# A change to a kernel

A Trainium2 kernel in raw Bass. Each change is traced through the code before it is run; then its result is given, and at the end why.

## The inputs

From the reference program:

~~~python
kernel_name = 'mk_cond_seq_d2_seqx_r4_4821d2'
~~~

The reference program's inputs, by name, type and shape:

~~~text
x: float32 [8, 512, 256]
cond_256: float32 [8, 64]
L0_cond_norm_w: float32 [256, 64]
L0_cond_up_w: float32 [2048, 256]
L0_cond_down_w: float32 [256, 1024]
L1_cond_attn_gamma_w: float32 [256, 64]
L1_cond_attn_beta_w: float32 [256, 64]
L1_cond_W_q: float32 [256, 256]
L1_cond_W_k: float32 [256, 256]
L1_cond_W_v: float32 [256, 256]
L1_cond_W_o: float32 [256, 256]
L1_cond_attn_alpha_w: float32 [256, 64]
L1_cond_ffn_gamma_w: float32 [256, 64]
L1_cond_ffn_beta_w: float32 [256, 64]
L1_cond_gate_w: float32 [1024, 256]
L1_cond_hidden_w: float32 [1024, 256]
L1_cond_out_w: float32 [256, 1024]
L1_cond_out_b: float32 [256]
L1_cond_ffn_alpha_w: float32 [256, 64]
~~~

## The kernel

This version passes the check below. Parts that the changes do not touch are left out, as marked.

~~~python
import concourse.bass as bass
from concourse import mybir
from contextlib import ExitStack
def cond_seq_kernel(nc, x_tok, xT, condT, vec_wT, up_wT, down_wT, wqT, wkT, wvT, woT, gate_wT, hidden_wT,
                    out_wT, out_b, out):
    f32 = mybir.dt.float32
    f32r = mybir.dt.float32r
    bf16 = mybir.dt.bfloat16
    ALU = mybir.AluOpType
    ACT = mybir.ActivationFunctionType
    AX = mybir.AxisListType
    P = 128
    B = condT.shape[1]
    C = condT.shape[0]
    D = vec_wT.shape[2]
    KD = D // P
    S = xT.shape[0] * P // B
# ... lines 18 to 20 left out
    NH = gate_wT.shape[1] // P
    HD = 16
    G = 4
    J = 4
    GP = G // 2
# ... lines 26 to 29 left out
    PARTS = ((0, 0), (0, 1), (1, 0))
    ROWS = 3 * HD
    SROWS = ROWS + 2
    ctx = ExitStack()
    with ctx:
        def sb(stack, name, shape, dt=f32, side="left"):
            return stack.enter_context(nc.sbuf_tensor(name, shape, dt, side=side))
        def sem(name):
            return ctx.enter_context(nc.semaphore(name))
# ... lines 39 to 43 left out
        single = [ctx.enter_context(nc.psum_tensor(f"bank{i}", [P, W], f32)) for i in range(6)]
        raw_pair = ctx.enter_context(nc.psum_tensor("raw_pair", [P, 2, W], f32))
        psum = [s[:] for s in single] + [raw_pair[:, half, :] for half in range(2)]
# ... lines 47 to 51 left out
        gate_w = [sb(ctx, f"gate_w{i}", [P, KD, NH * P], f32r) for i in range(2)]
        hidden_w = [sb(ctx, f"hidden_w{i}", [P, KD, NH * P], f32r) for i in range(2)]
        out_w = [sb(ctx, f"out_w{i}", [P, NH, D], f32r) for i in range(2)]
# ... lines 55 to 76 left out
        rowmax = sb(ctx, "rowmax", [P, J * T])
        shift = sb(ctx, "shift", [P, 2 * J * T], f32r)
        shift_rows = sb(ctx, "shift_rows", [P, 2 * J * T])
# ... lines 80 to 84 left out
        out_st = up_st[:, 1, :].rearrange("p (k n) -> p k n", k=NH)
# ... lines 86 to 106 left out
        late = [(q_st, wq, wqT), (k_st, wk, wkT), (v_st, wv, wvT), (o_st, wo, woT),
                (hidden_st, hidden_w, hidden_wT), (out_st, out_w, out_wT), (gate_st, gate_w, gate_wT)]
        WO = 3
        CHUNKS = [slice(FF, FF + W), slice(0, W), slice(FF + W, FF + 2 * W), slice(W, 2 * W)]
# ... lines 111 to 149 left out
        pair_full = [sem("bank_a_full"), sem("bank_b_full")]
        pair_free = [sem("bank_a_free"), sem("bank_b_free")]
        q_in_high = sem("q_in_high")
        q_in_low = sem("q_in_low")
        f_in_high = sem("f_in_high")
        f_in_copied = sem("f_in_copied")
        f_in_low = sem("f_in_low")
        qk_high = sem("qk_high")
        stacked = [sem(f"stacked{m}") for m in range(2)]
        raw_full = sem("raw_full")
        raw_read = sem("raw_read")
        raw_one_full = sem("raw_one_full")
        raw_one_read = sem("raw_one_read")
        shift_high = sem("shift_high")
# ... lines 164 to 169 stand in the diff
        o_read = sem("o_read")
        norm_steps = sem("norm_steps")
        on_done = sem("on_done")
        on_high = sem("on_high")
        on_low = sem("on_low")
        x2_done = [sem(f"x2_done{m}") for m in range(2)]
        square3_done = sem("square3_done")
# ... lines 177 to 183 left out
        prod_low = sem("prod_low")
# ... lines 185 to 194 left out
        CREDIT2 = {pair_free[0]: 1, pair_free[1]: 1, raw_read: 1, exp_done: 1, pv_done: 2, o_read: 1, on_low: 1,
                   shift_loaded: 1, prod_low: 1, q_in_low: 1, f_in_low: 2,
                   x2_done[0]: 1, x2_done[1]: 1, y_done: 2, y_stored[0]: 1, y_stored[1]: 1}
        def credited(s, value):
            return value + CREDIT1.get(s, CREDIT2.get(s, 0))
# ... lines 200 to 223 left out
        gate_bank = psum[0:2]
        val_bank = psum[2:4]
        down_bank = psum[5]
        xn_bank = psum[4]
# ... lines 228 to 350 left out
        def pe_tile(pe, n):
            def up(j, part, bank, col, free, full):
# ... lines 353 to 356 left out
                steps = [(a, w, k) for k in range(KD) for a, w in PARTS]
                for i, (a, w, k) in enumerate(steps):
                    last = nc.tensor.matmul(bank[j][:], xs_part[a][:, m % 2, k, :],
                                            up_w[w][:, k, col + j * W:col + (j + 1) * W],
                                            start=(i == 0), stop=(i == len(steps) - 1))
# ... lines 362 to 383 left out
        def dve_tile(dve, n):
# ... lines 385 to 392 left out
            def gate(j):
# ... lines 394 to 401 left out
            if live(n, UP):
                gate(0)
# ... lines 404 to 409 left out
            if live(n, UP):
                m = n - UP
                gate(1)
# ... lines 413 to 446 left out
        def load_late_sp(sp, numbers):
            for n in numbers:
                dst, _, src = late[n]
# ... lines 450 to 470 left out
        def late_high_act(act, i):
            n, part = PIECES[i]
            src, dst, _ = late[n]
            act.wait_ge(weight_loaded[n], 2 * J * 16 if n == WO else 16)
            nc.scalar.activation(piece(dst[0], part), piece(src, part), ACT.Copy).then_inc(high_done, 1)
        def late_low_pool(pool, i):
            n, part = PIECES[i]
            src, dst, _ = late[n]
# ... lines 479 to 484 left out
        def xf_of(c):
            return (xa_part, xf_part)[(c + 1) % 2]
# ... lines 487 to 502 left out
        def constants_pool(pool):
            for s, value in list(CREDIT1.items()) + list(CREDIT2.items()):
# ... lines 505 to 511 left out
        def vector_pe(v, k):
            return nc.tensor.matmul(psum[7][:, (v * KD + k) * B:(v * KD + k + 1) * B],
# ... lines 514 to 519 left out
        def vectors_pe(pe):
# ... lines 521 to 526 left out
            for v in range(2):
                last = nc.tensor.matmul(psum[6][0:B, v * D:(v + 1) * D], cond_sb[:], vec_w[:, 5 + v, :],
                                        start=True, stop=True)
            last.then_inc(vectors_done, 1)
        def mean_pe(pe):
            pe.wait_ge(consts_ready, 4)
            pe.wait_ge(down_steps, 1)
            nc.tensor.matmul(psum[5][:, 0:1], ones[:], absum[:], start=True, stop=True).then_inc(mean_summed, 1)
        def vectors_view():
            return psum[7][:, 0:5 * KD * B].rearrange("p (v b) -> p b v", b=B)
# ... lines 537 to 544 left out
        def alphas_dve(dve):
            dve.wait_ge(vectors_done, 3)
            dve.wait_ge(small_loaded, 16 * 2)
            nc.vector.tensor_copy(alpha_sb[:, 0:2, :], psum[6][0:B, :].rearrange("b (a n) -> b a n", a=2)) \
# ... lines 549 to 561 left out
        def down_mean_dve(dve):
            dve.wait_ge(mean_summed, 1)
            nc.vector.tensor_scalar(mean[:], psum[5][:, 0:1], 1.0 / (FF * D), 1e-5, ALU.mult, ALU.max) \
# ... lines 565 to 578 left out
        def phase1_program(eng, tile_step, before):
            for n in range(STEPS):
                before(eng, n)
# ... lines 582 to 587 left out
        HALF_BANK = (psum[3], psum[2])
# ... lines 589 to 592 left out
        def before_sp(sp, n):
            if n == 0:
                load_up_sp(sp, (0,))
            elif n == 1:
                load_up_sp(sp, (1, 2, 3))
            elif n == 2:
                load_down_sp(sp)
                load_late_sp(sp, (0, 1, 2, 3))
            elif n == 3:
                sp.wait_ge(up_low, len(CHUNKS))
                load_late_sp(sp, (4, 5))
            elif n == T + 2:
                sp.wait_ge(down_steps, 6)
                load_late_sp(sp, (6,))
            elif n == 2 * T:
                store_alphas_sp(sp)
            elif n == XA_AT:
# ... lines 610 to 612 left out
            elif n == XA_NEXT_AT:
# ... lines 614 to 617 left out
            elif n >= B * T:
                shift_part_sp(sp, 0, 0, n - B * T)
            elif 0 <= n - STACK_AT < 4:
                sp.wait_ge(stack_ones, 2)
                for w, half, r in STACK_SP[2 * (n - STACK_AT):2 * (n - STACK_AT) + 2]:
                    sp.wait_ge(pair_free[w], credited(pair_free[w], 1))
                    stack_dma(sp, 0, 0, w, half, r)
        def before_act(act, n):
# ... lines 626 to 628 left out
            elif n == 1:
# ... lines 630 to 637 left out
            for w in range(2):
                if n == QK_AT[w] + 1:
                    act.wait_ge(alpha_stored, 16)
                    qk_act(act, 0, w, 0, psum[6 + w])
# ... lines 642 to 656 left out
        def before_pe(pe, n):
            if n == 0:
                scale_pe(pe)
            for w in range(2):
                if n == QK_AT[w]:
                    pe.wait_ge(par_ready, 2)
                    pe.wait_ge(alpha_done, 3)
                    qk_pe(pe, 0, 0, w, 0, psum[6 + w])
# ... lines 665 to 667 left out
        def drain_fill_pe(pe):
            for i in range(DRAIN_FILL):
                nc.tensor.matmul(psum[0][:], wo[0][:, i % GP, 0:P], wo[1][:, 0:2, :].rearrange("p g n -> p (g n)"),
                                 start=(i == 0), stop=(i == DRAIN_FILL - 1))
        def before_dve(dve, n):
# ... lines 673 to 675 left out
            elif n == 1:
                for i in range(1, len(CHUNKS)):
                    up_low_dve(dve, i)
            elif n == STORE:
                vectors_dve(dve)
                alphas_dve(dve)
            for w in range(2):
                if n == QK_AT[w] + 1:
                    qk_dve(dve, 0, w, 0, psum[6 + w])
# ... lines 685 to 690 left out
        hid = [sb(ctx, f"hid{i}", [P, NH, S], f32r) for i in range(2)]
        v_ext = sb(ctx, "v_ext", [P, T, G * J, HD + 1])
        probs = sb(ctx, "probs", [P, 2 * J, S])
# ... lines 694 to 697 left out
        x2 = sb(ctx, "x2", [P, T, D])
        o_sb = sb(ctx, "o_sb", [P, S])
        o_tok = sb(ctx, "o_tok", [P, S])
        o_pair = sb(ctx, "o_pair", [P, S])
        inv_sum = sb(ctx, "inv_sum", [P, S // 32, 1])
        ss3 = sb(ctx, "ss3", [P, T])
        ms3 = sb(ctx, "ms3", [P, T])
# ... lines 705 to 712 stand in the diff
        RAWS = 2 * T
        AHEAD = RAWS + 3
        HALVES = 2 * G * T
        SHIFTS = 8 * 16
        STACK = 12 * 16
        RESERVED = NH - 2
        def staging(m, w, early=False):
            if m == 0 or early:
                return split[:, 2 + w, :], split[:, 6 + w, :]
            return hid[0][:, RESERVED + w, :], hid[1][:, RESERVED + w, :]
        PROJECTION = [(a, m, k) for k in range(KD) for a, m in PARTS]
        def qk_pe(pe, c, m, w, use, bank=None):
            bank = ab[w] if bank is None else bank
            pe.wait_ge(q_in_low, credited(q_in_low, c + 1))
            pe.wait_ge(pair_free[w], credited(pair_free[w], use))
            weight = (wq, wk)[w]
            for i, (a, wp, k) in enumerate(PROJECTION):
                last = nc.tensor.matmul(bank[:], weight[wp][:, k, m * P:(m + 1) * P], xa_of(c)[a][:, k, :],
                                        start=(i == 0), stop=(i == 5))
            last.then_inc(pair_full[w], 1)
        def qk_act(act, m, w, use, bank=None, early=False):
            bank = ab[w] if bank is None else bank
            act.wait_ge(pair_full[w], use + 1)
            nc.scalar.activation(staging(m, w, early)[0], bank[:], ACT.Copy, scale=SOFTMAX_SCALE if w == 0 else 1.0) \
                .then_inc(qk_high, 1)
        def qk_dve(dve, m, w, n, bank=None, early=False):
            bank = ab[w] if bank is None else bank
            dve.wait_ge(qk_high, n + w + 1)
            high, low = staging(m, w, early)
            nc.vector.scalar_tensor_tensor(low, bank[:], SOFTMAX_SCALE if w == 0 else 1.0, high.bitcast(f32),
                                           ALU.mult, ALU.subtract).then_inc(pair_free[w], 1)
        def stacks_of(b, m):
            if (b, m) == (1, 0):
                return hid[0][:, 2:2 + G, :], hid[1][:, 2:2 + G, :]
            return q_stack[:, G * m:G * (m + 1), :], k_stack[:, G * m:G * (m + 1), :]
        def stack_dma(eng, c, m, w, half, r, early=False):
# ... lines 749 to 752 left out
        def stack_sp(sp, c, m, uses, scores=None, all_rows=False, early=False):
            for w in range(2):
                sp.wait_ge(pair_free[w], credited(pair_free[w], uses[w] + 1))
                if scores is not None:
# ... lines 757 to 760 left out
        def stack_act(act, c, m, half, use, scores=None):
            act.wait_ge(pair_free[1], credited(pair_free[1], use + 1))
            if scores is not None:
# ... lines 764 to 766 left out
        def v_pe(pe, c, m, use):
            pe.wait_ge(q_in_low, credited(q_in_low, c + 1))
            pe.wait_ge(pair_free[m], credited(pair_free[m], use))
            for t in range(HALF):
                tok = (m * HALF + t) * P
                for i, (a, wp, k) in enumerate(PROJECTION):
                    last = nc.tensor.matmul(ab[m][:, t * D:(t + 1) * D], xa_of(c)[a][:, k, tok:tok + P],
                                            wv[wp][:, k, :], start=(i == 0), stop=(i == 5))
            last.then_inc(pair_full[m], 1)
        def v_act(act, c, m, use):
            act.wait_ge(pv_done, credited(pv_done, c * 16))
            act.wait_ge(pair_full[m], use + 1)
            nc.scalar.activation(v_ext[:, m * HALF:(m + 1) * HALF, :, 0:HD],
                                 ab[m][:].rearrange("p (t h d) -> p t h d", t=HALF, d=HD), ACT.Copy) \
                .then_inc(pair_free[m], 1)
        AHEAD_FIRST = AHEAD + 1
        LAST_PAUSE = 5
        def raw_of(b, h, ffn):
# ... lines 785 to 789 left out
            return raw_at(b, h + AHEAD_FIRST) if h < HALVES - (AHEAD_FIRST - AHEAD) else None
        def raw_at(b, n):
            return b + n // (RAWS * G), n % (RAWS * G) // RAWS, n % RAWS
        def raw_pe(pe, b, g, e, half):
            slot, qt = 2 * (g % 2) + e // T, e % T
            q_rows, k_rows = stacks_of(b, g // 2)
# ... lines 796 to 799 left out
            rows = slice(64 * half, 64 * half + ROWS)
            mm = nc.tensor.matmul(raw_pair[:, half, :], q_rows[rows, slot, qt * P:(qt + 1) * P],
                                  k_rows[rows, slot, :], start=True, stop=True)
            if half == 0:
                mm.then_inc(raw_full, 1)
        def raw_half_pe(pe, b, g, e, half, n):
            slot, qt = 2 * (g % 2) + e // T, e % T
            q_rows, k_rows = stacks_of(b, g // 2)
            before = b * (RAWS * G) + RAWS * g + e
# ... lines 809 to 812 left out
            else:
                pe.wait_ge(raw_read, credited(raw_read, before))
            rows = slice(64 * half, 64 * half + ROWS)
            nc.tensor.matmul(raw_pair[:, half, :], q_rows[rows, slot, qt * P:(qt + 1) * P],
                             k_rows[rows, slot, :], start=True, stop=True) \
# ... lines 818 to 826 left out
        def shift_dve(dve, b, g):
            n = J * T
# ... lines 829 to 836 left out
        def shift_dma(eng, b, g, part, i):
            row = ROWS + part
            dst = stacks_of(b, g // 2)[0][row:row + 65:64, 2 * (g % 2):2 * (g % 2) + 2, :].rearrange("h s (q i r) -> h s q i r", q=T, r=32)
            first = 32 * i + J * T * part
            eng.dma_start(dst[:, :, :, i, :].bitcast(f32), shift_rows[first:first + J * T, :]) \
# ... lines 842 to 849 left out
                for i in range((P // 32, second)[part]):
                    shift_dma(sp, b, g, part, i)
        def shift_act(act, b, g):
            act.wait_ge(shift_turned, b * G + (g + 1))
            for i in range(P // 64, P // 32):
                shift_dma(act, b, g, 1, i)
        def score_pe(pe, b, g, kt, j):
# ... lines 857 to 874 stand in the diff
                pe.wait_ge(pair_free[m], credited(pair_free[m], v_use[m] + 1))
            pe.wait_ge(exp_done, credited(exp_done, b * 64 + (16 * g + J * (kt + 1))))
            if kt == 0:
                pe.wait_ge(o_read, credited(o_read, b * G + g))
            for j in range(J):
                last = nc.tensor.matmul(o_bank[32 * j:32 * j + HD + 1, :], v_ext[:, kt, J * g + j, :],
                                        probs[:, (kt % 2) * J + j, :], start=(kt == 0), stop=(kt == T - 1))
# ... lines 882 to 903 left out
        def normalise_act(act, b, gp, wo_use=None):
            act.wait_ge(on_done, b * GP + (gp + 1))
            if wo_use is not None:
                act.wait_ge(pair_free[1], credited(pair_free[1], wo_use + 1))
# ... lines 908 to 912 left out
        def bank_view(m):
            return ab[m][:].rearrange("p (t n) -> p t n", t=HALF)
        def halves(tile, m):
            return tile[:, m * HALF:(m + 1) * HALF, :]
        def by_tiles(tile):
            return tile[:].rearrange("p (t n) -> p t n", t=HALF)
        def wo_pe(pe, c, t, use):
            m = t // HALF
            if t == 0:
                pe.wait_ge(on_low, credited(on_low, c * GP + GP))
            if t % HALF == 0:
                pe.wait_ge(pair_free[m], credited(pair_free[m], use))
            steps = [(a, wp, gp) for gp in range(GP) for a, wp in PARTS]
            for i, (a, wp, gp) in enumerate(steps):
                last = nc.tensor.matmul(ab[m][:, (t % HALF) * D:(t % HALF + 1) * D],
                                        split[:, 4 * a + gp, t * P:(t + 1) * P], wo[wp][:, gp, :],
                                        start=(i == 0), stop=(i == len(steps) - 1))
            if t % HALF == HALF - 1:
                last.then_inc(pair_full[m], 1)
        def wo_dve(dve, c, m, use):
            dve.wait_ge(aalpha_loaded, (c + 1) * 16)
            dve.wait_ge(pair_full[m], use + 1)
            dve.wait_ge(y_done, credited(y_done, 2 * c - 1 + m))
            nc.vector.tensor_tensor(by_tiles(scratch[m]), bank_view(m),
                                    aalpha[:].unsqueeze(1).broadcast_to([P, HALF, D]), ALU.mult) \
                .then_inc(pair_free[m], 1)
        def x2_dve(dve, c, m, use, rows=None):
            dve.wait_ge(x1_loaded, (c + 1) * 16)
            if rows is None:
                dve.wait_ge(y_stored[m], credited(y_stored[m], c * 16))
            dve.wait_ge(pair_free[m], credited(pair_free[m], use + 1))
            nc.vector.tensor_tensor(halves(rows or x2, m), halves(x1_in, m), by_tiles(scratch[m]), ALU.add) \
                .then_inc(x2_done[m], 1)
        def squares_act(act, c, m, rows=None, junk=None):
            act.wait_ge(x2_done[m], credited(x2_done[m], c + 1))
            for t in range(m * HALF, (m + 1) * HALF):
                last = nc.scalar.activation((junk or scratch[m])[:, (t % HALF) * D:(t % HALF + 1) * D], (rows or x2)[:, t, :],
# ... lines 950 to 958 left out
        def scaled_wo_pool(pool, step):
            halves_of = [x_in[:, 2 * n:2 * n + 2, :, :].rearrange("p t k n -> p t (k n)") for n in range(2)]
            scale = aalpha[:].unsqueeze(1).broadcast_to([P, GP, D])
            if step < 2:
                pool.wait_ge(aalpha_loaded, B * 16)
                nc.gpsimd.tensor_tensor(halves_of[step], wo[step][:].bitcast(f32), scale, ALU.mult) \
                    .then_inc(alpha_product, 1)
            elif step == 2:
# ... lines 967 to 980 left out
        def normed_dve(dve, c, rows=None, normed=None):
            dve.wait_ge(rstd3_done, c + 1)
            for t in range(HALF):
                last = nc.vector.tensor_scalar((normed or normed_rows)(t), (rows or x2)[:, t, :], rstd3[:, t:t + 1], None, ALU.mult)
            last.then_inc(xn3_done, 1)
        def normed_act(act, c, rows=None, normed=None):
            act.wait_ge(rstd3_done, c + 1)
            for t in range(HALF, T):
                last = nc.scalar.activation((normed or normed_rows)(t), (rows or x2)[:, t, :], ACT.Copy,
                                            scale=rstd3[:, t:t + 1])
            last.then_inc(xn3_done, 1)
        def bias_pool(pool, c, rows=None):
            pool.wait_ge(fbias_loaded, (c + 1) * 16)
            pool.wait_ge(xn3_done, 2 * c + 2)
            rows = rows or x2
            nc.gpsimd.tensor_tensor(rows[:], rows[:], fbias[:].unsqueeze(1).broadcast_to([P, T, D]), ALU.add) \
                .then_inc(x2_biased, 1)
        def xf_pe(pe, c, use, normed=None):
            pe.wait_ge(xn3_done, 2 * c + 2)
            for k in (0, 1) if normed else (1, 0):
                pe.wait_ge(pair_free[k], credited(pair_free[k], use[k]))
                for t in range(T):
                    last = nc.tensor.transpose(ab[k][:, t * P:(t + 1) * P], (normed or normed_rows)(t)[:, k * P:(k + 1) * P],
                                               ident[:])
                last.then_inc(pair_full[k], 1)
        def affine_dve(dve, c):
            nc.vector.tensor_copy(affine[:], par[:, c, FGAM:FGAM + 2 * KD]).then_inc(affine_ready, 1)
        def xf_dve(dve, c, use):
            dve.wait_ge(pair_free[1], credited(pair_free[1], use[1] + 1))
            nc.vector.tensor_copy(xf_of(c)[0][:, 1, :].rearrange("p (t n) -> p t n", t=T), x_in[:, :, 1, :]) \
                .then_inc(f_in_copied, 1)
        def affine_rows_act(act, c, k):
            nc.scalar.activation(x_in[:, :, k, :], ab[k][:].rearrange("p (t n) -> p t n", t=T), ACT.Identity,
                                 bias=affine[:, KD + k:KD + k + 1], scale=affine[:, k:k + 1]).then_inc(pair_free[k], 1)
        def rounded_rows_act(act, c, k):
            nc.scalar.activation(xf_of(c)[0][:, k, :], ab[k][:], ACT.Identity,
                                 bias=affine[:, KD + k:KD + k + 1], scale=affine[:, k:k + 1]) \
                .then_inc((f_in_high, f_in_copied)[k], 1)
        def xf_act(act, c, use, splits):
            act.wait_ge(affine_ready, c + 1)
            act.wait_ge(q_in_low, credited(q_in_low, splits))
            act.wait_ge(pair_full[1], use[1] + 1)
            affine_rows_act(act, c, 1)
            act.wait_ge(pair_full[0], use[0] + 1)
            rounded_rows_act(act, c, 0)
            affine_rows_act(act, c, 0)
        def last_xf_act(act, c, use):
            act.wait_ge(affine_ready, c + 1)
            act.wait_ge(q_in_low, credited(q_in_low, B))
            act.wait_ge(pair_full[0], use[0] + 1)
            rounded_rows_act(act, c, 0)
            affine_rows_act(act, c, 0)
        def xf_pool(pool, c, use, order):
            for k in order:
                pool.wait_ge(pair_free[k], credited(pair_free[k], use[k] + 1))
                if k == 1:
                    pool.wait_ge(f_in_copied, c + 1)
                nc.gpsimd.tensor_tensor(xf_of(c)[1][:, k, :].rearrange("p (t n) -> p t n", t=T), x_in[:, :, k, :],
# ... lines 1039 to 1045 stand in the diff
            pe.wait_ge(f_in_copied, c + 1)
            pe.wait_ge(pair_free[n], credited(pair_free[n], use + (max(f - 1, 0) if spare else f)))
            weight = (gate_w, hidden_w)[n]
            for i, (a, wp, k) in enumerate([(a, wp, k) for a, wp in PARTS for k in order]):
                if n == 0 and f == 0 and a == 1:
                    pe.wait_ge(f_in_low, credited(f_in_low, KD * c + (order.index(k) + 1)))
                last = nc.tensor.matmul(work_bank(n, f, spare)[:], weight[wp][:, k, f * P:(f + 1) * P], xf_of(c)[a][:, k, :],
                                        start=(i == 0), stop=(i == 5))
            last.then_inc(pair_full[n], 1)
        def gate_act(act, c, f, use, spare=False):
            act.wait_ge(pair_full[0], use + (f + 1))
            if f > 0:
                act.wait_ge(pair_free[1], credited(pair_free[1], use + f))
            nc.scalar.activation(scratch[0][:], work_bank(0, f, spare)[:], ACT.Tanh, scale=0.5).then_inc(tanh_done, 1)
        def gate_dve(dve, c, f, spare=False):
            dve.wait_ge(tanh_done, c * NH + (f + 1))
            nc.vector.scalar_tensor_tensor(scratch[0][:], scratch[0][:], 1.0, work_bank(0, f, spare)[:], ALU.add, ALU.mult) \
                .then_inc(pair_free[0], 1)
        def product_dve(dve, c, f, use, spare=False):
            dve.wait_ge(pair_free[0], credited(pair_free[0], use + (f + 1)))
            dve.wait_ge(prod_low, credited(prod_low, c * NH + f))
            dve.wait_ge(pair_full[1], use + (f + 1))
            nc.vector.scalar_tensor_tensor(scratch[1][:], scratch[0][:], 0.5, work_bank(1, f, spare)[:], ALU.mult, ALU.mult) \
                .then_inc(pair_free[1], 1)
        def product_act(act, c, f, use, staged):
            if f == RESERVED:
                act.wait_ge(stacked[1], staged * STACK)
            act.wait_ge(pair_free[1], credited(pair_free[1], use + (f + 1)))
            nc.scalar.activation(hid[0][:, f, :], scratch[1][:], ACT.Copy).then_inc(prod_high, 1)
        def product_pool(pool, c, f):
            pool.wait_ge(prod_high, c * NH + (f + 1))
            nc.gpsimd.tensor_tensor(hid[1][:, f, :], scratch[1][:], hid[0][:, f, :].bitcast(f32), ALU.subtract) \
# ... lines 1078 to 1085 stand in the diff
            for i in range(half * n, half * n + n):
                a, wp, f = steps[i]
                last = nc.tensor.matmul(ab[m][:, (t % HALF) * D:(t % HALF + 1) * D], hid[a][:, f, t * P:(t + 1) * P],
# ... lines 1089 to 1094 stand in the diff
            dve.wait_ge(pair_full[m], use + 1)
            nc.vector.tensor_tensor(by_tiles(scratch[m]), bank_view(m),
                                    fscale[:].unsqueeze(1).broadcast_to([P, HALF, D]), ALU.mult).then_inc(pair_free[m], 1)
        def out_pool(pool, c, m, use):
            pool.wait_ge(x2_biased, c + 1)
            pool.wait_ge(pair_free[m], credited(pair_free[m], use + 1))
# ... lines 1101 to 1107 stand in the diff
        def plan(ffn, following):
            table = [[] for _ in range(HALVES)]
            if ffn:
                table[0] = [("qk", 1, 0), ("qk", 1, 1)]
                for m in range(2):
                    table[V_AT[m]] = [("v", m)]
            else:
                table[0] = [("v", 0)]
                table[3] = [("v", 1)]
            if following:
                for w in range(2):
                    table[(QK0_AT if ffn else QK0_FIRST)[w]] = [("qk", 0, w)]
            if ffn:
                table[WO_AT] = [("wo", 0), ("wo", 1)]
                table[WO_AT + 1] = [("wo", 2), ("wo", 3)]
                table[XF_AT] = [("xf",)]
                for f in range(NH):
# ... lines 1125 to 1136 stand in the diff
                orders = ["qk1", "v", "wo"] + qk0 + ["xf"], ["qk1", "wo", "v", "xf"] + qk0
            else:
                orders = ["v"] + qk0, ["v"] + qk0
            at = {stage: tuple(order.index(stage) for order in orders) for stage in orders[0]}
            n = len(orders[0])
            at["hidden"] = n
            at["out"] = n + NH
            return at, (n + NH + 1 if ffn else n)
# ... lines 1145 to 1150 left out
        def fill_behind_pe(pe, u, at):
            pe.wait_ge(pair_free[1], credited(pair_free[1], u + at["xf"][1] + 1))
            for i in range(FILL):
                nc.tensor.matmul(ab[1][:], wo[0][:, i % GP, 0:P], wo[1][:, 0:2, :].rearrange("p g n -> p (g n)"),
                                 start=(i == 0), stop=(i == FILL - 1))
        def fill_last_pe(pe, h, u, at):
            if h == LAST_FILLS[0]:
                pe.wait_ge(pair_free[0], credited(pair_free[0], u + at["wo"][0] + 1))
            for i in range(LAST_FILL):
                nc.tensor.matmul(ab[0][:], wo[0][:, i % GP, 0:P], wo[1][:, 0:2, :].rearrange("p g n -> p (g n)"),
                                 start=(i == 0), stop=(i == LAST_FILL - 1))
        def fill_pe(pe, h, u, at, count):
            if h == FILL_NEXT:
                pe.wait_ge(pair_free[0], credited(pair_free[0], u + at["qk0"][0] + 1))
            for i in range(count):
                nc.tensor.matmul(ab[0][:], wo[0][:, i % GP, 0:P], wo[1][:, 0:2, :].rearrange("p g n -> p (g n)"),
# ... lines 1167 to 1171 left out
        def excursion_pe(pe, b, h, ffn, following):
            g, kt = h // 2 // T, h // 2 % T
            raws = raw_of(b, h, ffn) is not None
            if raws:
                rb, rg, e = raw_of(b, h, ffn)
            for x in range(2):
                score_pe(pe, b, g, kt, 2 * (h % 2) + x)
                if raws and ffn:
# ... lines 1180 to 1185 stand in the diff
                if not ffn and h == 1:
                    pe.wait_ge(pair_free[1], credited(pair_free[1], 2))
                excursion_pe(pe, b, h, ffn, following)
                if not ffn and h == 2:
                    turn_pe(pe, B * T - 1)
                if not ffn and h == 3:
                    pe.wait_ge(xa_done, credited(xa_done, B * T))
                n = h // 2
                if h % 2 == 0 and (n > 0 or ffn):
                    pb, pg = last_of(b, n // T) if n % T == 0 else (b, n // T)
                    values_pe(pe, pb, pg, (n - 1) % T, both(u, at["v"]) if n in (1, 1 + HALF) else None)
                if not ffn and not table[h] and (h % 2 == 1 and h > 1 or h in LONG_FILLS):
                    fill_pe(pe, h, u, at, LONG_FILLS.get(h, FILL))
                if not following and h == XF_AT + 1:
                    fill_behind_pe(pe, u, at)
                if not following and h in LAST_FILLS:
                    fill_last_pe(pe, h, u, at)
                for p in table[h]:
                    if p[0] == "qk":
                        qk_pe(pe, b if p[1] == 1 else b + 1, p[1], p[2], u + at[f"qk{p[1]}"][p[2]])
                    elif p[0] == "v":
                        v_pe(pe, b, p[1], u + at["v"][p[1]])
                    elif p[0] == "wo":
# ... lines 1209 to 1223 stand in the diff
                    elif p[0] == "qk" and p[1:] != (1, 0):
                        if not ffn and p[2] == 0:
                            act.wait_ge(stacked[1], STACK)
                        qk_act(act, p[1], p[2], u + at[f"qk{p[1]}"][p[2]])
                if ffn and h == V_AT[1] + 1:
                    v_act(act, b, 1, u + at["v"][1])
                for x in range(2):
                    exp_act(act, b, g, kt, 2 * (h % 2) + x)
                if not following and h in (14, 22):
                    shift_act(act, b, h // 8 + 1)
                for p in done:
                    if p[0] == "hidden":
                        product_act(act, b - 1, p[1], u + at["hidden"], b + 1)
                        if not following and p[1] == 3:
# ... lines 1238 to 1251 left out
                if following > 1 and h == SPLIT_NEXT:
# ... lines 1253 to 1258 left out
                if ffn and h == WO_AT + 3:
                    normed_act(act, b - 1)
                if ffn and h == XF_AT:
                    xf_act(act, b - 1, both(u, at["xf"]), b + 2 if following else b + 1)
                if ffn and following and h in (TO_STACK, TO_STACK + 1):
                    stack_act(act, b + 1, 0, h - TO_STACK, u + at["qk0"][1], b * 64 + 32)
        def dve_batch(dve, b, u, ffn, following):
# ... lines 1266 to 1272 stand in the diff
                    elif ffn and p == ("qk", 0, 0):
                        qk_dve(dve, 0, 0, 4 * b + 4)
                    elif p[0] == "wo" and p[1] % HALF == HALF - 1:
                        wo_dve(dve, b - 1, p[1] // HALF, u + at["wo"][p[1] // HALF])
                        if p[1] == T - 1:
                            x2_dve(dve, b - 1, 1, u + at["wo"][1])
                    elif p[0] == "hidden":
                        product_dve(dve, b - 1, p[1], u + at["hidden"])
                    elif p[0] == "out" and p[1] % HALF == HALF - 1 and p[2] == 1:
                        out_dve(dve, b - 1, p[1] // HALF, u + at["out"])
# ... lines 1283 to 1287 left out
                if h < HALVES and raw_of(b, h, ffn) is not None:
# ... lines 1289 to 1303 left out
                for p in done:
                    if p[0] == "gate":
                        gate_dve(dve, b - 1, p[1])
                    elif p == ("qk", 1, 1):
                        qk_dve(dve, 1, 1, 4 * b + 2)
                    elif not ffn and p == ("qk", 0, 0):
                        qk_dve(dve, 0, 0, 4 * b + 4)
                if h < HALVES and h % 8 == 0 and (g > 0 or ffn):
# ... lines 1312 to 1315 left out
                    qk_dve(dve, 1, 0, 4 * b + 2)
                if h == 0 and ffn:
                    turn_dve(dve, b - 1, GP - 1)
                if h % 8 == 1 and g > 0:
                    divide_dve(dve, b, g - 1)
                if h % 8 == 2 and g == 2:
                    turn_dve(dve, b, 0)
        def pool_batch(pool, b, u, ffn, following):
# ... lines 1324 to 1330 stand in the diff
                    normalise_pool(pool, b, 0)
                if following > 1 and h == SPLIT_NEXT:
                    split_xa_pool(pool, b + 2)
                if ffn and h == WO_AT + 3:
                    rstd_pool(pool, b - 1)
                if ffn and h == XF_AT:
                    xf_pool(pool, b - 1, both(u, at["xf"]), (1, 0))
                    bias_pool(pool, b - 1)
                for p in done:
                    if p[0] == "hidden":
                        product_pool(pool, b - 1, p[1])
                        if not following and p[1] < 4:
                            scaled_wo_pool(pool, p[1])
                    elif p[0] == "out" and p[1] % HALF == HALF - 1 and p[2] == 1:
                        out_pool(pool, b - 1, p[1] // HALF, u + at["out"])
# ... lines 1346 to 1353 left out
        def sp_store(sp, c):
            for m in range(2):
                sp.wait_ge(y_done, credited(y_done, 2 * c + (m + 1)))
                sp.dma_start(out[c, m * HALF * P:(m + 1) * HALF * P, :].rearrange("(t p) n -> p t n", p=P),
                             halves(x2, m)).then_inc(y_stored[m], 16)
        def sp_batch(sp, b, u, ffn, following):
            at = uses(ffn, following)[0]
# ... lines 1361 to 1366 left out
            if ffn:
                sp.wait_ge(f_in_low, credited(f_in_low, b * KD))
# ... lines 1369 to 1371 left out
            if following > 1:
# ... lines 1373 to 1377 left out
            if ffn:
                shift_sp(sp, b, 2, P // 32 if following else P // 64)
            if ffn and following:
# ... lines 1381 to 1383 left out
            shift_sp(sp, b, 3, P // 32 if following else P // 64)
            if following:
# ... lines 1386 to 1390 left out
        LAST_BANKS = (psum[2], psum[5], psum[6], psum[7])
# ... lines 1392 to 1408 left out
        def act_before(act):
# ... lines 1410 to 1415 left out
            nc.scalar.activation(exp_junk[:], minus_half[:, 0:1], ACT.Exp)
# ... lines 1417 to 1421 left out
        def act_after(act):
# ... lines 1423 to 1427 left out
            for f in range(NH):
# ... lines 1429 to 1439 left out
        def pool_after(pool):
# ... lines 1441 to 1444 left out
            for f in range(NH):
# ... lines 1446 to 1459 left out
        LAST_WO_BANKS = (psum[6], psum[7], psum[3], psum[1])
        def last_wo_pe(pe, gp, part):
            for t in range(T):
                a, wp = part
                last = nc.tensor.matmul(LAST_WO_BANKS[t][:, 0:D], split[:, 4 * a + gp, t * P:(t + 1) * P], wo[wp][:, gp, :],
                                        start=(gp == 0 and part == PARTS[0]), stop=(gp == GP - 1 and part == PARTS[-1]))
                if gp == GP - 1 and part == PARTS[-1]:
                    last.then_inc(last_wo_full, 1)
        def last_x2_dve(dve, t):
# ... lines 1469 to 1472 left out
            if t % HALF == HALF - 1:
                last.then_inc(x2_done[t // HALF], 1)
        def fill_last(pe, count):
            for i in range(count):
                nc.tensor.matmul(psum[2][:], wo[0][:, i % GP, 0:P], wo[1][:].rearrange("p g n -> p (g n)"),
                                 start=(i == 0), stop=(i == count - 1))
        def last_out_pe(pe, t, half):
            pe.wait_ge(prod_low, credited(prod_low, (B - 1) * NH + NH // 2 * (half + 1)))
            steps = [(a, wp, f) for f in range(NH) for a, wp in PARTS]
            n = len(steps) // 2
            for i in range(half * n, half * n + n):
                a, wp, f = steps[i]
                last = nc.tensor.matmul(LAST_BANKS[t][:, 0:D], hid[a][:, f, t * P:(t + 1) * P], out_w[wp][:, f, :],
                                        start=(i == 0), stop=(i == len(steps) - 1))
            if half == 1:
                last.then_inc(out_full, 1)
        def first_hidden_pe(pe, c):
            pe.wait_ge(f_in_high, c + 1)
            pe.wait_ge(f_in_copied, c + 1)
            for parts in (PARTS[:2], PARTS[2:]):
                if parts == PARTS[2:]:
                    pe.wait_ge(f_in_low, credited(f_in_low, KD * (c + 1)))
                for n, weight in enumerate((gate_w, hidden_w)):
                    for i, (a, wp, k) in enumerate([(a, wp, k) for a, wp in parts for k in range(KD)]):
                        last = nc.tensor.matmul(work_bank(n, 0, True)[:], weight[wp][:, k, 0:P], xf_of(c)[a][:, k, :],
                                                start=(parts == PARTS[:2] and i == 0),
                                                stop=(parts == PARTS[2:] and i == KD - 1))
                    if parts == PARTS[2:]:
                        last.then_inc(pair_full[n], 1)
        def pe_after(pe):
            values_pe(pe, B - 1, G - 1, T - 1)
            pe.wait_ge(raw_read, credited(raw_read, B * RAWS * G))
            pe.wait_ge(pair_free[0], credited(pair_free[0], END))
            pe.wait_ge(scaled_low, 1)
            pe.wait_ge(on_low, credited(on_low, (B - 1) * GP + 1))
            for part in PARTS:
# ... lines 1509 to 1513 left out
            for part in PARTS[:2]:
                last_wo_pe(pe, GP - 1, part)
            pe.wait_ge(on_low, credited(on_low, B * GP))
            last_wo_pe(pe, GP - 1, PARTS[2])
# ... lines 1518 to 1523 left out
            for f in range(1, NH):
                for n in range(2):
                    hidden_pe(pe, B - 1, n, f, END + 1, True)
# ... lines 1527 to 1553 left out
        def last_xf_dve(dve):
            c = B - 1
            dve.wait_ge(affine_ready, c + 1)
            dve.wait_ge(pair_full[1], END + 1)
            scale, bias = affine[:, 1:2], affine[:, KD + 1:KD + 2]
            nc.vector.tensor_scalar(xf_of(c)[0][:, 1, :], ab[1][:], scale, bias, ALU.mult, ALU.add) \
                .then_inc(f_in_copied, 1)
            nc.vector.tensor_scalar(x_in[:, :, 1, :], ab[1][:].rearrange("p (t n) -> p t n", t=T), scale, bias,
                                    ALU.mult, ALU.add).then_inc(pair_free[1], 1)
            dve.wait_ge(pair_free[0], credited(pair_free[0], END + 1))
            nc.vector.tensor_tensor(xf_of(c)[1][:, 0, :].rearrange("p (t n) -> p t n", t=T), x_in[:, :, 0, :],
                                    xf_of(c)[0][:, 0, :].rearrange("p (t n) -> p t n", t=T).bitcast(f32),
                                    ALU.subtract).then_inc(f_in_low, 1)
# ... lines 1567 to 1587 left out
        with nc.Block() as block:
            @block.sync
            def _(sp):
                phase2_program(sp, sp_before, sp_batch, sp_after)
            @block.scalar
            def _(act):
                phase2_program(act, act_before, act_batch, act_after)
            @block.gpsimd
            def _(pool):
                phase2_program(pool, pool_before, pool_batch, pool_after)
            @block.tensor
            def _(pe):
                phase2_program(pe, pe_before, pe_batch, pe_after)
            @block.vector
            def _(dve):
# ... lines 1603 to 1634 left out
~~~

## The check

Each version is built for the chip and then run in the instruction-level simulator with its race detector on. The run must end, and the outputs must be finite and agree with the reference within bounds. A version can fail by a data race, a semaphore race, a deadlock, NaN or inf, wrong values, a read of memory that it has not written, or a refusal by the build. The simulator fills memory that was never written with NaN and refuses most reads of bytes that still belong to an earlier tile. The race detector takes semaphore waits and drains, with what follows from them, as order. Queue order serves between TensorE's matmuls and transposes, except in the row-tile case below; on another engine it does not order a compute instruction's write after an earlier compute instruction's read, whatever the distance. It also counts as data races, when nothing orders them, two engines on one PSUM bank and 32-partition quadrant, reads included; two matmuls from different row tiles of one tiling mode into one bank and quadrant; and two Pool instructions in which different Q7 cores both read or both write the same 16 partitions, the cores being counted from each operand's start partition. A wait on an engine's compute instruction covers its earlier compute instructions. Most reads of SBUF or PSUM bytes last written under another tensor's name are refused, padding included.

## Change 1, to the kernel above

~~~diff
--- before.py
+++ after.py
@@ -164,6 +164,8 @@
         shift_low = sem("shift_low")
         shift_turned = sem("shift_turned")
         shift_loaded = sem("shift_loaded")
+        lower_done = sem("lower_done")
+        upper_done = sem("upper_done")
         score_full = sem("score_full")
         exp_done = sem("exp_done")
         pv_done = sem("pv_done")
@@ -705,8 +707,9 @@
         affine = sb(ctx, "affine", [P, 2 * KD])
         rstd3 = sb(ctx, "rstd3", [P, T])
         scratch = [sb(ctx, f"scratch{i}", [P, W]) for i in range(2)]
-        score_bank = psum[0:3]
+        score_bank = psum[0:2]
         ab = psum[3:5]
+        turn_bank = (psum[2], psum[3], psum[4])
         o_bank = psum[5]
         SOFTMAX_SCALE = HD ** -0.5
         HALF = T // 2
@@ -857,18 +860,18 @@
             half, slot = j % 2, 2 * (g % 2) + j // 2
             q_rows, k_rows = stacks_of(b, g // 2)
             c = 16 * g + J * kt + j
-            pe.wait_ge(exp_done, credited(exp_done, b * 64 + (c - 2 if c >= 3 else 0)))
+            pe.wait_ge(exp_done, credited(exp_done, max(b * 64 + c - 1, 0)))
             if kt == 0 and j == 0:
                 pe.wait_ge(shift_loaded, credited(shift_loaded, (b * G + (g + 1)) * SHIFTS))
             rows = slice(64 * half, 64 * half + SROWS)
-            nc.tensor.matmul(score_bank[c % 3][:], k_rows[rows, slot, kt * P:(kt + 1) * P], q_rows[rows, slot, :],
+            nc.tensor.matmul(score_bank[c % 2][:], k_rows[rows, slot, kt * P:(kt + 1) * P], q_rows[rows, slot, :],
                              start=True, stop=True).then_inc(score_full, 1)
         def exp_act(act, b, g, kt, j):
             if j == 0:
                 act.wait_ge(pv_done, credited(pv_done, b * 16 + (4 * g + kt - 1)))
             c = 16 * g + J * kt + j
             act.wait_ge(score_full, b * 64 + (c + 1))
-            nc.scalar.activation(probs[:, (kt % 2) * J + j, :], score_bank[c % 3][:], ACT.Exp).then_inc(exp_done, 1)
+            nc.scalar.activation(probs[:, (kt % 2) * J + j, :], score_bank[c % 2][:], ACT.Exp).then_inc(exp_done, 1)
         def values_pe(pe, b, g, kt, v_use=None):
             if v_use is not None:
                 m = kt // HALF
@@ -1039,7 +1042,40 @@
                                         xf_of(c)[0][:, k, :].rearrange("p (t n) -> p t n", t=T).bitcast(f32),
                                         ALU.subtract).then_inc(f_in_low, 1)
         def work_bank(n, f, spare):
-            return psum[n] if spare and f % 2 == 0 else ab[n]
+            if spare:
+                return psum[n] if f % 2 == 0 else ab[n]
+            return turn_bank[(2 * f + n) % 3]
+        LOWER, UPPER = slice(0, 64), slice(64, 128)
+        def hidden_free_pe(pe, c, n, f, use):
+            if n == 0 and f > 1:
+                pe.wait_ge(pair_free[1], credited(pair_free[1], use + f - 1))
+            elif n == 0 and f == 1:
+                pe.wait_ge(pair_free[1], credited(pair_free[1], use))
+            elif n == 1:
+                pe.wait_ge(pair_free[0], credited(pair_free[0], use + f))
+        def hidden_lower_pe(pe, c, n, f, use):
+            hidden_free_pe(pe, c, n, f, use)
+            if n == 0 and f == 0:
+                pe.wait_ge(f_in_high, c + 1)
+                pe.wait_ge(f_in_copied, c + 1)
+            weight = (gate_w, hidden_w)[n]
+            for i, (a, wp, k) in enumerate([(a, wp, k) for a, wp in PARTS for k in (1, 0)]):
+                if n == 0 and f == 0 and a == 1:
+                    pe.wait_ge(f_in_low, credited(f_in_low, KD * c + (2 - k)))
+                last = nc.tensor.matmul(work_bank(n, f, False)[:], weight[wp][LOWER, k, f * P:(f + 1) * P],
+                                        xf_of(c)[a][LOWER, k, :], start=(i == 0), stop=False)
+                if i == 5:
+                    last.then_inc(lower_done, 1)
+                yield
+        def hidden_upper_pe(pe, c, n, f, use, lowers):
+            pe.wait_ge(lower_done, lowers)
+            weight = (gate_w, hidden_w)[n]
+            for i, (a, wp, k) in enumerate([(a, wp, k) for a, wp in PARTS for k in (1, 0)]):
+                last = nc.tensor.matmul(work_bank(n, f, False)[:], weight[wp][UPPER, k, f * P:(f + 1) * P],
+                                        xf_of(c)[a][UPPER, k, :], start=False, stop=(i == 5))
+                if i == 5:
+                    last.then_inc(pair_full[n], 1)
+                yield
         def hidden_pe(pe, c, n, f, use, spare=False):
             order = (0, 1) if spare else (1, 0)
             pe.wait_ge(f_in_high, c + 1)
@@ -1078,8 +1114,7 @@
                 .then_inc(prod_low, 1)
         def out_pe(pe, c, t, half, use):
             m = t // HALF
-            if half == 0 and t % HALF == 0:
-                pe.wait_ge(pair_free[m], credited(pair_free[m], use))
+            out_free_pe(pe, t, half, use - NH)
             pe.wait_ge(prod_low, credited(prod_low, c * NH + NH // 2 * (half + 1)))
             steps = [(a, wp, f) for f in range(NH) for a, wp in PARTS]
             n = len(steps) // 2
@@ -1089,6 +1124,48 @@
                                         out_w[wp][:, f, :], start=(i == 0), stop=(i == len(steps) - 1))
             if t % HALF == HALF - 1 and half == 1:
                 last.then_inc(pair_full[m], 1)
+        def out_steps(half):
+            steps = [(a, wp, f) for f in range(NH) for a, wp in PARTS]
+            n = len(steps) // 2
+            return list(enumerate(steps))[half * n:half * n + n]
+        def out_half_pe(c, t, i, step, rows):
+            a, wp, f = step
+            return nc.tensor.matmul(ab[t // HALF][:, (t % HALF) * D:(t % HALF + 1) * D],
+                                    hid[a][rows, f, t * P:(t + 1) * P], out_w[wp][rows, f, :],
+                                    start=(rows == LOWER and i == 0), stop=(rows == UPPER and i == len(PARTS) * NH - 1))
+        def out_free_pe(pe, t, half, hidden_use):
+            if half == 0 and t == 0:
+                pe.wait_ge(pair_free[1], credited(pair_free[1], hidden_use + NH - 1))
+            elif half == 0 and t == HALF:
+                pe.wait_ge(pair_free[0], credited(pair_free[0], hidden_use + NH))
+        def out_lower_pe(pe, c, t, half, hidden_use):
+            out_free_pe(pe, t, half, hidden_use)
+            n = OUT_PIECES.index((t, half))
+            if n >= 2:
+                pe.wait_ge(upper_done, (len(OUT_PIECES) - 2) * c + n - 1)
+            pe.wait_ge(prod_low, credited(prod_low, c * NH + NH // 2 * (half + 1)))
+            for n, (i, step) in enumerate(out_steps(half)):
+                last = out_half_pe(c, t, i, step, LOWER)
+                if n == len(out_steps(half)) - 1:
+                    last.then_inc(lower_done, 1)
+                if n % 2 == 1:
+                    yield
+        def out_upper_pe(pe, c, t, half, lowers):
+            pe.wait_ge(lower_done, lowers)
+            for n, (i, step) in enumerate(out_steps(half)):
+                last = out_half_pe(c, t, i, step, UPPER)
+                if n == len(out_steps(half)) - 1:
+                    last.then_inc(pair_full[t // HALF] if half == 1 and t % HALF == HALF - 1 else upper_done, 1)
+                if n % 2 == 1:
+                    yield
+        def beside_pe(lower, upper):
+            for _ in range(6):
+                for half in (lower, upper):
+                    if half is not None:
+                        next(half)
+            for half in (lower, upper):
+                if half is not None:
+                    next(half, None)
         def out_dve(dve, c, m, use):
             dve.wait_ge(fscale_loaded, (c + 1) * 16)
             dve.wait_ge(prod_low, credited(prod_low, c * NH + NH))
@@ -1101,7 +1178,7 @@
             nc.gpsimd.tensor_tensor(halves(x2, m), halves(x2, m), by_tiles(scratch[m]), ALU.add).then_inc(y_done, 1)
         WO_AT = 2
         QK0_FIRST, QK0_AT, V_AT, TO_STACK = (5, 7), (5, 7), (1, 4), 16
-        OUT_PIECES = ([(0, 0)], [(2, 0)], [(0, 1)], [(1, 0)], [(1, 1)], [(2, 1)], [(3, 0)], [(3, 1)])
+        OUT_PIECES = ((0, 0), (2, 0), (0, 1), (2, 1), (1, 0), (3, 0), (1, 1), (3, 1))
         LAST_PIECES = ((0, 0), (0, 1), (1, 0), (1, 1), (2, 0), (2, 1), (3, 0), (3, 1))
         LAST_OUT_AT = (25, 27, 29, 31)
         XF_AT, FFN_AT, OUT_AT, SPLIT_NEXT = 6, 8, 24, 25
@@ -1125,12 +1202,18 @@
                     table[FFN_AT + 2 * f] = [("gate", f)]
                     table[FFN_AT + 2 * f + 1] = [("hidden", f)]
                 if following:
-                    for n, pieces in enumerate(OUT_PIECES):
-                        table[OUT_AT + n] = [("out", t, half) for t, half in pieces]
+                    for n, (t, half) in enumerate(OUT_PIECES):
+                        table[OUT_AT + n] = [("out", t, half)]
                 else:
                     for h, (t, half) in zip(LAST_OUT_AT, LAST_PIECES):
                         table[h] = [("out", t, half)]
             return table
+        LOWERS = 2 * NH + len(OUT_PIECES)
+        def finished(table, following, h):
+            before = table[h - 1] if h > 0 else []
+            skewed = ("gate", "hidden", "out") if following else ("gate", "hidden")
+            done = [p for p in (table[h - 2] if h > 1 else []) if p[0] in skewed]
+            return done + [p for p in before if p[0] not in skewed or h == HALVES]
         def uses(ffn, following):
             qk0 = ["qk0"] * (following > 0)
             if ffn:
@@ -1180,6 +1263,16 @@
                     raw_pe(pe, rb, rg, e, 1 - x)
                 elif raws:
                     raw_half_pe(pe, rb, rg, e, 1 - x, h)
+        def lower_pe(pe, b, p, u, at):
+            if p[0] == "out":
+                return out_lower_pe(pe, b - 1, p[1], p[2], u + at["hidden"])
+            return hidden_lower_pe(pe, b - 1, 0 if p[0] == "gate" else 1, p[1], u + at["hidden"])
+        def upper_pe(pe, b, p, u, at):
+            if p[0] == "out":
+                lowers = LOWERS * (b - 1) + 2 * NH + OUT_PIECES.index(p[1:]) + 1
+                return out_upper_pe(pe, b - 1, p[1], p[2], lowers)
+            n = 0 if p[0] == "gate" else 1
+            return hidden_upper_pe(pe, b - 1, n, p[1], u + at["hidden"], LOWERS * (b - 1) + 2 * p[1] + n + 1)
         def pe_batch(pe, b, u, ffn, following):
             table, at = plan(ffn, following), uses(ffn, following)[0]
             for h in range(HALVES):
@@ -1209,15 +1302,18 @@
                         wo_pe(pe, b - 1, p[1], u + at["wo"][p[1] // HALF])
                     elif p[0] == "xf":
                         xf_pe(pe, b - 1, both(u, at["xf"]))
-                    elif p[0] == "out":
+                    elif p[0] == "out" and not following:
                         out_pe(pe, b - 1, p[1], p[2], u + at["out"])
                     else:
-                        hidden_pe(pe, b - 1, 0 if p[0] == "gate" else 1, p[1], u + at["hidden"])
+                        lower = lower_pe(pe, b, p, u, at)
+                        beside_pe(lower, None if h == FFN_AT else upper_pe(pe, b, table[h - 1][0], u, at))
+                if ffn and h == (HALVES - 1 if following else OUT_AT):
+                    beside_pe(None, upper_pe(pe, b, table[h if following else h - 1][0], u, at))
         def act_batch(act, b, u, ffn, following):
             table, at = plan(ffn, following), uses(ffn, following)[0]
             for h in range(HALVES):
                 g, kt = h // 2 // T, h // 2 % T
-                done = table[h - 1] if h > 0 else []
+                done = finished(table, following, h)
                 for p in done:
                     if p[0] == "gate":
                         gate_act(act, b - 1, p[1], u + at["hidden"])
@@ -1266,7 +1362,7 @@
             table, at = plan(ffn, following), uses(ffn, following)[0]
             for h in range(HALVES + 1):
                 g = h // 2 // T
-                done = table[h - 1] if h > 0 else []
+                done = finished(table, following, h)
                 for p in done:
                     if p == ("qk", 0, 1):
                         qk_dve(dve, 0, 1, 4 * b + 4)
@@ -1324,7 +1420,7 @@
             table, at = plan(ffn, following), uses(ffn, following)[0]
             for h in range(HALVES + 1):
                 g = h // 2 // T
-                done = table[h - 1] if h > 0 else []
+                done = finished(table, following, h)
                 if ffn and h == 1:
                     normalise_pool(pool, b - 1, GP - 1)
                 if g == 2 and h % 8 == 4:
~~~

### Trace

1. The hunks, in order.
- New semaphores `lower_done`, `upper_done`.
- `score_bank` shrinks to `psum[0:2]`; new `turn_bank = (psum[2], psum[3], psum[4])`.
- `score_pe` and `exp_act` use `c % 2`; the `exp_done` wait becomes `max(b*64 + c - 1, 0)`.
- `work_bank` without `spare` rotates over `turn_bank[(2f+n) % 3]`; new `hidden_free_pe`, `hidden_lower_pe` (rows 0:64), `hidden_upper_pe` (rows 64:128).
- `out_pe` calls `out_free_pe`; new lower and upper halves of the out matmuls into `ab[t // HALF]`; `beside_pe` interleaves two generators.
- `OUT_PIECES` is reordered and flattened; `plan` follows it.
- `finished` delays consumers of gate, hidden and out by one step; `LOWERS`, `lower_pe`, `upper_pe`; `pe_batch` pairs the lower half of step h with the upper half of step h-1.

2. Constants. `HALVES = 2*G*T` with `OUT_AT + 7 = 31` gives T = 4 and HALF = 2. `FFN_AT + 2*NH = OUT_AT` gives NH = 8, so `LOWERS` = 24. W = 512 fp32 is one bank, and `HALF * D = W` gives D = 256.

3. Score banks. `exp_done` has credit 1. The old wait was `c-2` for three banks, which by plain counting means exp c-3 done if the net offset is zero. Adding the credit to the wait is matched by the initial increments of `constants_pool`, so the offset is zero. The new wait `c-1` means exp c-2 has finished, and c-2 is the last reader of bank `c % 2`. At c = 0 of batch b it waits for 64b-1 exps, which covers exp 62 of the earlier batch, on bank 0. That closes it. Consecutive scores use rows 0 and 64 but land in different banks.

4. Bank rotation. Numbering s = 2f+n, the bank is 2 + s % 3: gate0 2, hid0 3, gate1 4, hid1 2, gate2 3, and so on to gate7 (s=14) 4 and hid7 (s=15) 2. A paired lower s and upper s-1 never share a bank. Upper s waits on `lower_done`, so the two row tiles of one bank are ordered. Reuse s+3 needs the reader of s.
- Gate f (f>1) follows hid f-2 (s = 2f-3). It waits `pair_free[1] >= use+f-1`, which is `product_dve` f-2. Correct.
- Hid f follows gate f-1 (s = 2f-2) and waits `pair_free[0] >= use+f`, which is `gate_dve` f-1. Correct.
- Hid0 on `ab[0]` waits `pair_free[0] >= use`, and gate1 on `ab[1]` waits `pair_free[1] >= use`, covering the earlier `ab` users.
- Gate0 on `psum[2]` follows hid7 of the previous batch. It waits on `f_in_high`; out pieces of that batch waited on `prod_low` at `c*NH+NH`, which follows `product_dve` 7 through ACT and Pool. Ordered.

5. Out banks. Piece (0,0) writes `ab[0]` = bank 3, last used by hid6 (s=13). It waits `pair_free[1] >= hidden_use + 7`, which is `product_dve` 6. Piece (2,0) writes bank 4, last used by gate7, and waits `pair_free[0] >= hidden_use + 8`. Both are right. Written bits: in bank 3 the order is lower(0,0), upper(0,0), lower(0,1), upper(0,1), then lower(1,0) with `start`, so the t=0 group ends before the t=1 start clears the bank's bits. Bank 4 has the same pattern with t = 2, 3.

6. `upper_done` counts. Piece n lower must follow upper of piece n-2, in the same bank and another row tile. Uppers of pieces 0 to 5 increment `upper_done`; pieces 6 (1,1) and 7 (3,1) increment `pair_full`. That is 6 per batch. The wait `6c + n - 1` means upper n-2 is done. For n=2, c=0: value 1, from upper(0,0), issued at h=25, before lower at h=26. For n=7: 6c+6, from piece 5, issued at h=30. All reachable. `lower_done`: 16 + 8 = 24 per following batch, and the last batch reads only `24(b-1) + 2f+n+1`. The counts agree.

7. Generators. `hidden_lower_pe` yields six times. `out_steps(half)` has 12 steps and yields on odd n, six times. `beside_pe` calls `next` six times without exhaustion. At h=24 with `following`, the upper is `table[23][0]` = hidden 7. Without `following`, `table[24]` is empty, and the extra `beside_pe` at `OUT_AT` runs upper of hidden 7. The build has nothing to trip on here.

8. Deadlock question on PE against ACT and DVE. At step h PE issues scores, then the pair. Lower gate f sits at h = 8+2f and needs `product_dve` f-2. Hid f-2 has its lower at 5+2f, upper at 6+2f, and is consumed at `done` of h = 7+2f. On DVE it needs `gate_dve` f-2 (h = 6+2f) and `prod_low` of f-3, which ACT raises after its exps of h = 5+2f. All of these precede PE step 8+2f. Lower hid f at 9+2f needs `gate_dve` f-1 at h = 8+2f, whose `gate_act` comes before the exps of that step and waits `pair_free[1] >= use+f-1`, DVE step 7+2f. No cycle.

9. Out pieces and `prod_low`. Lower(0,0) at h=24 needs `product_dve` 6 (hid6 at h=21, consumed at 23) and `prod_low` 4: met. Lower(2,0) at h=25 needs `gate_dve` 7 at h=24: met. Lower(0,1) at h=26 needs `prod_low` 8; hid7 (h=23) is consumed at h=25, with `product_act` after the exps of h=25, whose scores PE has already issued. Met. In the last batch `out_pe(0,0)` sits at h=25 and (0,1) at h=27, also met.

10. Tail consumers. Piece (1,1) is at h=30 and (3,1) at h=31. At h = 32 `finished` returns `table[30]` and `table[31]`, so `out_dve` runs m=0 then m=1, and `out_pool` likewise. Scratch: `out_dve` waits on `prod_low` for all products before writing `scratch[m]`. `out_dve(1)` increments `pair_free[1]` after all products, as before. The next batch's `qk` at h=0 waits on `pair_free` as before. In the last batch `done` at h=32 holds `table[31]` only, unchanged.

11. Shifted consumers against other users. `scratch[0]` is written by `gate_act` f after `product_dve` f-1 by its existing wait. `product_act` for `f == RESERVED` moves from h=22 to 23 and still waits on `stacked[1]`; the stack DMAs at h = 16, 17 precede it. `scaled_wo_pool` moves one step later with its own semaphores; its lines 967 to 980 are left out. DVE lines 1283 to 1303 are left out too.

12. Row-tile collisions with neighbours. Half-row matmuls sit beside scores (banks 0, 1) and raws (banks 6, 7), all distinct banks. After the last batch, `LAST_BANKS` and `fill_last` write `psum[2]` with full 128 rows after `prod_low` or later waits, a different tiling mode from the 64-row writes. `psum[2]` at first gate0 (b=1) was last used in phase 1 and batch 0; any use there precedes the `f_in_high` chain as far as the printed lines show. `fill_behind_pe` writes `ab[1]` at h=7 in full-row mode, before gate1 lower at h=10 in queue order, and the check counts only row tiles of one tiling mode. In the last batch `fill_last_pe` writes `ab[0]` at `LAST_FILLS`, whose values are left out; its wait on the `wo` use suggests steps before `XF_AT`.

13. Weighing. No printed line yields a race, cycle or wrong sum. The riskiest new access is `out_lower_pe` writing a bank that the other row tile wrote two pieces earlier; `pe.wait_ge(upper_done, (len(OUT_PIECES) - 2) * c + n - 1)` closes it. Residual risks are a row-tile conflict in omitted lines and a semaphore-race report on the new counters. The forecast is a pass.

Verdict before the run: it passes the check (chance of passing: 72 in 100).

### Result

The version passed the check. It also gave the right result on a Trainium2 chip.

## Why change 1 passed

A near version failed with a data race:

~~~text
PsumBankConflict: PSUM bank conflict (core 0): PE WRITE(bank3) and the earlier PE WRITE(bank3) both use PSUM bank 3, partitions 0-31, and nothing orders them: the earlier instruction is PE instruction #1875 and engine PE is only synchronized with PE instructions through #1851. PSUM collision: two Tensor Engine matmuls from different row tiles (stationary operands at SBUF partitions 64 and 0, tiling mode 64x128) write the same PSUM bank quadrant (partitions 0-127 and 0-127) without ordering. The PE array runs different row tiles of one tiling mode concurrently; on trn2 this is NRT error 1004 (PSUM_COLLISION) at 4 or more fp32 columns per matmul and silently wrong sums at 1-2 columns.
[cut]
~~~

From that version to this one:

~~~diff
--- before.py
+++ after.py
@@ -166,5 +166,5 @@
         shift_loaded = sem("shift_loaded")
         lower_done = sem("lower_done")
-        even_tile_done = sem("even_tile_done")
+        upper_done = sem("upper_done")
         score_full = sem("score_full")
         exp_done = sem("exp_done")
@@ -1141,6 +1141,7 @@
         def out_lower_pe(pe, c, t, half, hidden_use):
             out_free_pe(pe, t, half, hidden_use)
-            if half == 0 and t % HALF == 1:
-                pe.wait_ge(even_tile_done, HALF * c + t // HALF + 1)
+            n = OUT_PIECES.index((t, half))
+            if n >= 2:
+                pe.wait_ge(upper_done, (len(OUT_PIECES) - 2) * c + n - 1)
             pe.wait_ge(prod_low, credited(prod_low, c * NH + NH // 2 * (half + 1)))
             for n, (i, step) in enumerate(out_steps(half)):
@@ -1154,6 +1155,6 @@
             for n, (i, step) in enumerate(out_steps(half)):
                 last = out_half_pe(c, t, i, step, UPPER)
-                if half == 1 and n == len(out_steps(half)) - 1:
-                    last.then_inc(pair_full[t // HALF] if t % HALF == HALF - 1 else even_tile_done, 1)
+                if n == len(out_steps(half)) - 1:
+                    last.then_inc(pair_full[t // HALF] if half == 1 and t % HALF == HALF - 1 else upper_done, 1)
                 if n % 2 == 1:
                     yield
~~~

The fragile place is the out stage, where each piece is split into row tiles `LOWER` and `UPPER` that write one bank: pieces 0, 2, 4, 6 use `ab[0]` (bank 3) and pieces 1, 3, 5, 7 use `ab[1]`. The rule comes from the Trainium skill, PSUM — Partial Sum Buffer: different row tiles must not write one bank at the same time, and software must order them. The message agrees with it, so queue order does not serve here.

Two waits close it. `pe.wait_ge(lower_done, lowers)` puts an upper half after its own lower half. `pe.wait_ge(upper_done, (len(OUT_PIECES) - 2) * c + n - 1)` puts the lower half of piece n after the upper half of piece n-2. Pieces 0 to 5 increment `upper_done`, 6 per batch, so piece (0,1) at c = 0 needs 1 and piece (3,1) needs 6.

The near version waited only under `half == 0 and t % HALF == 1`, and its `half == 0` uppers incremented nothing. Lower (0,1) at h = 26 thus had no wait naming upper (0,0) at h = 25, both in bank 3. That is likely the pair reported, with stationary operands at partitions 64 and 0; the message gives only #1875 and #1851.

The trace in hindsight. Step 6 decided it: it asked what orders a lower half after the other row tile's write two pieces earlier and counted 6 increments per batch, the very wait that the near version lacked.

Step 8 is false in one clause: "`prod_low` of f-3, which ACT raises". ACT raises `prod_high` in `product_act`; Pool raises `prod_low` in `product_pool`, at the same h = 5+2f, so no cycle follows.

Step 11 offers the wrong DMAs for the wait on `stacked[1]`: the call at h = 16, 17, `stack_act(act, b + 1, 0, h - TO_STACK, ...)`, passes m = 0, and the calls that stack m = 1 are on left-out lines.

Step 3 (credits in `constants_pool`), step 11 and step 12 (`LAST_FILLS`, earlier users of `psum[2]`) rested on left-out lines. The pass settles, for the checker, those doubts and the feared semaphore race on the new counters.

To carry over. When a matmul group is split into 64-row halves that write one PSUM bank, list that bank's writes in issue order and find a semaphore wait or an explicit drain at every switch of row tile, upper to lower as well as lower to upper.
